# A change to a kernel

A Trainium2 kernel in raw Bass. Each change is traced through the code before it is run; then its result is given, and at the end why.

## The inputs

From the reference program:

~~~python
kernel_name = 'mk_flamingo_gated_d2_seqx_r4_9b6004'
~~~

The reference program's inputs, by name, type and shape:

~~~text
x: float32 [8, 256, 512]
ctx_2048: float32 [8, 256, 512]
g_xattn: float32 [2]
g_ffn: float32 [2]
L0_xattn_q_w: float32 [512, 512]
L0_xattn_q_b: float32 [512]
L0_xattn_k_w: float32 [512, 512]
L0_xattn_k_b: float32 [512]
L0_xattn_v_w: float32 [512, 512]
L0_xattn_v_b: float32 [512]
L0_xattn_k_img_w: float32 [512, 512]
L0_xattn_k_img_b: float32 [512]
L0_xattn_v_img_w: float32 [512, 512]
L0_xattn_v_img_b: float32 [512]
L0_xattn_o_w: float32 [512, 512]
L0_xattn_o_b: float32 [512]
L0_xattn_norm_q_w: float32 [512]
L0_xattn_norm_k_w: float32 [512]
L0_xattn_norm_k_img_w: float32 [512]
L0_ffn_w_gate: float32 [2048, 512]
L0_ffn_w_up: float32 [2048, 512]
L0_ffn_w_down: float32 [512, 2048]
L0_ffn_ln_weight: float32 [2048]
L1_xattn_Wq: float32 [512, 2048]
L1_xattn_Wk: float32 [512, 2048]
L1_xattn_Wv: float32 [512, 2048]
L1_xattn_Wo: float32 [2048, 512]
L1_ffn_ln1_w: float32 [512]
L1_ffn_ln2_w: float32 [512]
L1_ffn_kv_d_w: float32 [512, 128]
L1_ffn_q_d_w: float32 [512, 128]
L1_ffn_k_u_w: float32 [128, 256]
L1_ffn_v_u_w: float32 [128, 512]
L1_ffn_q_u_w: float32 [128, 256]
L1_ffn_rope_k_w: float32 [512, 256]
L1_ffn_rope_q_w: float32 [128, 256]
L1_ffn_o_w: float32 [512, 512]
L1_ffn_sh_gate: float32 [512, 256]
L1_ffn_sh_up: float32 [512, 256]
L1_ffn_sh_down: float32 [256, 512]
L1_ffn_r_gate: float32 [7, 512, 256]
L1_ffn_r_up: float32 [7, 512, 256]
L1_ffn_r_down: float32 [7, 256, 512]
L1_ffn_router_w: float32 [512, 7]
L1_ffn_router_b: float32 [7]
~~~

## The kernel

This version passes the check below. Parts that the changes do not touch are left out, as marked.

~~~python
from contextlib import ExitStack
import numpy as np
import concourse.bass as bass
from concourse import mybir
ALU = mybir.AluOpType
ACT = mybir.ActivationFunctionType
AX = mybir.AxisListType
F32 = mybir.dt.float32
F32R = mybir.dt.float32r
BF16 = mybir.dt.bfloat16
F16 = mybir.dt.float16
I32 = mybir.dt.int32
U32 = mybir.dt.uint32
P = 128
BATCH, SEQ, D = 8, 256, 512
TOK = BATCH * SEQ
TILES = TOK // P
TB = SEQ // P
C = D // P
NH = 16
# ... lines 21 to 36 left out
class Chain:
    def __init__(self, eng, sem, begun):
        self.eng, self.sem, self.begun, self.base, self.n = eng, sem, begun, 0, 0
    def turn(self, base):
        self.base, self.n = base, 0
# ... lines 42 to 44 left out
    def wait(self):
        self.eng.wait_ge(self.sem, self.base + self.n)
# ... lines 47 to 56 left out
class Picks:
    def __init__(self, nc, ctx):
        def sb(name, shape, dt=F32):
            return ctx.enter_context(nc.sbuf_tensor(f"picks_{name}", shape, dt, side="right"))
        self.pick, self.share, self.spread = sb("pick", [P, C, P], F32R), sb("share", [P, 2, D // NH]), sb("spread", [P, 2, P])
PER_WEIGHT = 8
class Handed:
    def __init__(self, nc, ctx, w_dram, banks):
        self.base = nc.sbuf_base
# ... lines 66 to 68 left out
        self.s_ps = banks
        self.w_dram = w_dram
        self.wq_dram = nc.dram_tensor("wq_scratch", (3, P, PER_WEIGHT * 1024), BF16, kind="Internal").ap()
class FirstTiles:
    F = 2048
    NB = F // 512
    def __init__(self, nc, ctx, handed, x_res):
# ... lines 76 to 80 left out
        banks = handed.s_ps[:, :, :, :].rearrange("p b t s -> p b (t s)")
        self.g_ps, self.u_ps, self.x_bank = banks[:, 0:2, :], banks[:, 2:4, :], banks[:, 3, :]
        def sem(name):
            return nc.alloc_semaphore(f"b_{name}")
# ... lines 85 to 88 left out
    def lay(self, base):
# ... lines 90 to 96 left out
        self.end = base
# ... lines 98 to 106 left out
        self.base = base
# ... lines 108 to 121 left out
    def find_x_scales(self, dve, chain, j):
        w_mean = self.handed.w_mean
        dve.wait_ge(self.xn_done, j * TB + TB)
        chain.step(dve.tensor_reduce(self.x_peak[:, :], self.xn[:, :, :], AX.X, ALU.max, apply_absolute_value=True))
# ... lines 126 to 137 left out
    def normalise(self, pool, j):
        pool.wait_ge(self.xt_ready, j)
        for t in range(TB):
            n = j * TB + t
            pool.tensor_tensor(self.xq[:, t, :], self.x_res[:, n, :], self.agg[:, n, 0:1].to_broadcast([P, D]), ALU.subtract).then_inc(self.centred, 1)
        for t in range(TB):
            n = j * TB + t
            pool.wait_ge(self.centred, n - 1)
            pool.tensor_tensor(self.xn[:, t, :], self.xq[:, t, :], self.rstd[:, n:n + 1].to_broadcast([P, D]), ALU.mult).then_inc(self.xn_done, 1)
# ... lines 147 to 187 left out
class Attention:
    def __init__(self, nc, ctx, tag, ident, units, s_ps):
        self.ident, self.units = ident[:, :], units
        def sb(name, shape, dt=F32):
            return ctx.enter_context(nc.sbuf_tensor(f"{tag}_{name}", shape, dt))
        self.prob = sb("prob", [P, 2, 4, SEQ])
        self.prob_hi, self.prob_lo = (sb(n, [P, TB, 4, SEQ], F32R) for n in ("prob_hi", "prob_lo"))
        self.neg_peak, self.mass, self.inv_mass = (sb(n, [P, 2, 4]) for n in ("neg_peak", "mass", "inv_mass"))
        self.s_ps = s_ps
        self.t_ps = ctx.enter_context(nc.psum_tensor(f"{tag}_t_ps", [P, TB, 512], F32))
        self.o_ps = ctx.enter_context(nc.psum_tensor(f"{tag}_o_ps", [P, 2, 512], F32))
        def sem(name):
            return nc.alloc_semaphore(f"{tag}_{name}")
        self.s_ready, self.peak_found, self.peak_done, self.exp_done = sem("s_ready"), sem("peak_found"), sem("peak_done"), sem("exp_done")
# ... lines 202 to 204 left out
    def scores(self, pe, b, u, q_of, k_of):
        n = b * self.units + u
        for j in range(4):
            if j % 2 == 0:
                pe.wait_ge(self.exp_done, 2 * n - 1 + j // 2 if u > 0 else 2 * n)
            mm = split_product(pe, self.s_ps[:, j, :], q_of(u, j), k_of(j), True, True)
            if j % 2 == 1:
                mm.then_inc(self.s_ready, 1)
    def find_peak(self, dve, b, u):
        n = b * self.units + u
        for half in range(2):
            js = slice(2 * half, 2 * half + 2)
            dve.wait_ge(self.s_ready, 2 * n + (half + 1))
            dve.tensor_reduce(self.neg_peak[:, u % 2, js], self.s_ps[:, js, :], AX.X, ALU.max, negate=True).then_inc(self.peak_done, 1)
    def exponentials(self, act, b, u):
        n = b * self.units + u
        act.wait_ge(self.t_ready, at(b, TB * self.units, TB * (u - 1)))
        for j in range(4):
            if j % 2 == 0:
                act.wait_ge(self.peak_done, 2 * n + (j // 2 + 1))
            ins = act.activation(self.prob[:, u % 2, j, :], self.s_ps[:, j, :], ACT.Exp, bias=self.neg_peak[:, u % 2, j:j + 1],
# ... lines 226 to 234 left out
    def normalise(self, pool, b, u):
        n = b * self.units + u
        for half in range(2):
# ... lines 238 to 240 left out
            pool.tensor_tensor(part, part, self.inv_mass[:, u % 2, js].unsqueeze(2).to_broadcast([P, 2, SEQ]), ALU.mult).then_inc(self.prob_done, 1)
    def turn(self, pe, b, u):
        n = b * self.units + u
        for j in range(4):
            if j % 2 == 0:
                pe.wait_ge(self.prob_done, 2 * n + (j // 2 + 1))
            for t in range(TB):
                if j == 0 and n > 0:
                    pe.wait_ge(self.turned_lo, TB * (n - 1) + t + 1)
                mm = pe.transpose(self.t_ps[:, t, j * P:(j + 1) * P], self.prob[:, u % 2, j, t * P:(t + 1) * P], self.ident)
# ... lines 251 to 276 left out
def image_attention(nc, x_res, ident, begun, x_dram, ctx_t, w_t, rows, gate, handed, picks, early, early_gate, early_ln):
    tag = "a"
    HD = D // NH
    SCALE = float(HD) ** -0.5
# ... lines 281 to 284 left out
    PIECE = 1024
# ... lines 286 to 289 left out
    with ExitStack() as ctx:
        def sb(name, shape, dt=F32):
            return ctx.enter_context(nc.sbuf_tensor(f"{tag}_{name}", shape, dt))
        def sem(name):
            return nc.alloc_semaphore(f"{tag}_{name}")
# ... lines 295 to 316 left out
        neg_peak = sb("neg_peak", [P, TB, P])
# ... lines 318 to 326 left out
        s_ps = handed.s_ps
# ... lines 328 to 338 left out
        blanked, picked, pick_done, spread_done = sem("blanked"), sem("picked"), sem("pick_done"), sem("spread_done")
# ... lines 340 to 343 left out
        s_ready, peak_done, st_ready, exp_done = sem("s_ready"), sem("peak_done"), sem("st_ready"), sem("exp_done")
# ... lines 345 to 389 left out
        def _(sp):
# ... lines 391 to 409 left out
            def load_piece(k):
# ... lines 411 to 416 left out
                cols = slice(n % PER_WEIGHT * PIECE, (n % PER_WEIGHT + 1) * PIECE)
                sp.dma_start(piece(k), handed.w_dram[n // PER_WEIGHT][:, cols]).then_inc(piece_in[r], 16)
            def store_piece(k):
                n = k - PIECES
                cols = slice(n % PER_WEIGHT * PIECE, (n % PER_WEIGHT + 1) * PIECE)
                sp.wait_ge(rounded, n + 1)
                sp.dma_start(handed.wq_dram[n // PER_WEIGHT][:, cols], piece(k).bitcast(BF16)[:, 0:PIECE]).then_inc(piece_out[buffer_of[k]], 16)
# ... lines 424 to 455 left out
        def _(pool):
# ... lines 457 to 473 left out
            pool.memset(neg_peak[:, :, :], 0.0).then_inc(blanked, 1)
            pool.memset(pick_f, 0.0).then_inc(blanked, 1)
            pool.memset(spread_f[:, :, :], 0.0).then_inc(blanked, 1)
            pool.memset(share[:, :, :], 1.0).then_inc(blanked, 1)
            pool.wait_ge(blanked, 4)
            for j in range(4):
                if j > 0:
                    pool.wait_ge(picked, C * j)
                for c in range(C):
                    pool.affine_select(out=pick_f[:, c, :], in_=pick_f[:, c, :], compare_op=ALU.not_equal, fill=1.0,
                                       base=-(HD * j + c), pattern=[[0, P]], channel_multiplier=1).then_inc(picked, 1)
            for r in range(2):
                for j in range(4):
                    mine = slice(HD * j, HD * (j + 1))
                    pool.affine_select(out=spread_f[:, r, mine], in_=spread_f[:, r, mine], compare_op=ALU.not_equal, fill=1.0,
                                       base=-(HD * j + r), pattern=[[0, HD]], channel_multiplier=1)
# ... lines 490 to 514 left out
        def _(pe):
# ... lines 516 to 520 left out
            def turned(of):
                def emit(bank):
                    for c in range(C):
                        mm = pe.transpose(bank[:, c * P:(c + 1) * P], of[:, c * P:(c + 1) * P], ident[:, :])
# ... lines 525 to 557 left out
            def turn_peaks(i):
                def emit(bank):
                    for t in range(TB):
                        mm = pe.transpose(bank[:, t * P:(t + 1) * P], neg_peak[:, t, :], ident[:, :])
                    return mm
                pe.wait_ge(peak_done, C * i + C)
                use("mt", i, emit)
            def scores(s, c):
# ... lines 566 to 570 left out
                else:
                    pe.wait_ge(peak_done, C * s + c)
                for t in range(TB):
                    tok = slice(t * P, (t + 1) * P)
                    for n, (q, k) in enumerate(((qt_hi, kt_lo), (qt_hi, kt_hi), (qt_lo, kt_hi))):
                        for j in range(4):
                            mine = slice(HD * j, HD * (j + 1))
                            mm = pe.matmul(s_ps[:, j, t, :], q[mine, c, tok], k[mine, c, :], start=n == 0, stop=n == 2)
                mm.then_inc(s_ready, 1)
            def turned_scores(i, c):
# ... lines 581 to 585 left out
                for t in range(TB):
                    tok = slice(t * P, (t + 1) * P)
                    for n, (k, q) in enumerate(((kt_lo, qt_hi), (kt_hi, qt_hi), (kt_hi, qt_lo))):
                        for j in range(4):
                            mine = slice(HD * j, HD * (j + 1))
                            pe.matmul(s_ps[:, j, t, :], k[mine, c, tok], q[mine, c, :], start=n == 0, stop=False)
                    for j in range(4):
                        mine = slice(HD * j, HD * (j + 1))
                        mm = pe.matmul(s_ps[:, j, t, :], pick[mine, c, :], peak_t[mine, :], start=False, stop=True)
                mm.then_inc(st_ready, 1)
            def weigh(i, c):
# ... lines 597 to 603 left out
                for t in range(TB):
                    for j in range(4):
                        head = slice((4 * c + j) * HD, (4 * c + j + 1) * HD)
                        mm = pe.matmul(o_ps[HD * j:HD * (j + 1), c % 2, :], v[:, i % 2, t, head], prob[:, n % 2, j, t, :],
                                       start=t == 0, stop=t == TB - 1)
                mm.then_inc(w_ready, 1)
            def masses(i, h, r):
                def emit(bank):
                    n = C * i + 2 * h + r
                    for t in range(TB):
                        for j in range(4):
                            mm = pe.matmul(bank[HD * j:HD * (j + 1), 0:SEQ], share[:, r, :], prob[:, n % 2, j, t, :],
# ... lines 616 to 638 left out
            pe.wait_ge(blanked, 4)
# ... lines 640 to 722 left out
        def _(act):
# ... lines 724 to 759 left out
            def exponentials(i, c):
# ... lines 761 to 770 left out
                for half in range(2):
                    js = slice(2 * half, 2 * half + 2)
                    act.activation(prob[:, n % 2, js], s_ps[:, js], ACT.Exp).then_inc(exp_done, 1)
# ... lines 774 to 874 left out
        def _(dve):
# ... lines 876 to 934 left out
            def low(name, s, t, to, high, done):
                dve.wait_ge(done, TB * s + t + 1)
                cols = slice(t * P, (t + 1) * P)
                dve.tensor_tensor(to[:, :, cols], chunks(bank_of(f"{name}{t}", s)), f32(high[:, :, cols]),
                                  ALU.subtract).then_inc(free_of(f"{name}{t}", s), 1)
            def find_peak(s, c):
                dve.wait_ge(s_ready, C * s + c + 1)
                if s > 0:
                    await_ready(dve, "mt", s - 1)
                dve.tensor_reduce(neg_peak[:, :, c::HD].rearrange("p t j -> p j t"), s_ps[:, :, :, :], AX.X, ALU.max,
                                  negate=True).then_inc(peak_done, 1)
# ... lines 946 to 964 left out
            def first_tiles():
                dve.tensor_copy(early.ident_h[:, :], ident[:, :]).then_inc(early.ident_done, 1)
# ... lines 967 to 972 left out
            def mean_magnitudes():
                await_ready(dve, "mean", 0)
                dve.tensor_reduce(total[:, :], bank_of("mean", 0)[:, 0:PIECES].rearrange("p (w k) -> p w k", w=3), AX.X,
# ... lines 976 to 1065 left out
def quantised_ffn(nc, x_res, ident, begun, handed, early, cross, cross_w, ctx_t):
# ... lines 1067 to 1070 left out
    with ExitStack() as ctx:
        def sb(name, shape, dt=F32):
            return ctx.enter_context(nc.sbuf_tensor(f"b_{name}", shape, dt))
        def sem(name):
            return nc.alloc_semaphore(f"b_{name}")
# ... lines 1076 to 1111 left out
        def _(pool):
            def weight(n, k):
# ... lines 1114 to 1116 left out
                cols = quarter(k)
                pool.tensor_tensor(hw[:, n % 2, cols], h[n % 2][:, cols], lnw[:, cols], ALU.mult).then_inc(hw_done, 1)
# ... lines 1119 to 1132 left out
        def _(pe):
# ... lines 1134 to 1153 left out
            for n in range(PERIODS):
# ... lines 1155 to 1162 left out
                if n == TILES:
                    pe.wait_ge(cross_xn, 1)
                    pe.wait_ge(early.sg_done, TILES * NB)
                    cross.turn_x(pe, 0, 0, ident)
                    cross.turn_x(pe, 1, 1, ident)
# ... lines 1168 to 1222 left out
        def _(dve):
# ... lines 1224 to 1231 left out
            def find_peak(n, half):
                dve.wait_ge(hw_done, n * NB + 2 * half + 2)
                chain.step(dve.tensor_reduce(h_peaks[:, n % 2, half:half + 1], hw[:, n % 2, half * F // 2:(half + 1) * F // 2], AX.X, ALU.max,
# ... lines 1235 to 1316 left out
class CrossHanded:
    def __init__(self, nc, ctx, base_of_w, banks):
        def sb(name, shape, dt=F32):
            return ctx.enter_context(nc.sbuf_tensor(f"bc_{name}", shape, dt, side="right"))
        def sem(name):
            return nc.alloc_semaphore(f"c_{name}")
# ... lines 1323 to 1326 left out
        self.both = at_offset("ctx", [P, 2, C, SEQ], F32R, self.base_of_context)
# ... lines 1328 to 1331 left out
        self.s_ps = banks[:, 2:4, :, :].rearrange("p b t s -> p (b t) s")
# ... lines 1333 to 1339 left out
        base = self.base = nc.sbuf_top
        def place(name, shape, dt, word):
            return nc.alloc_sbuf_tensor_at(f"bc_{name}", shape, dt, offset=base + 4 * word)
# ... lines 1343 to 1404 left out
    def turn_x(self, pe, n, t, ident):
        def emit(bank):
            for c in range(C):
                mm = pe.transpose(bank[:, c * P:(c + 1) * P], self.xn[:, t, c * P:(c + 1) * P], ident[:, :])
            return mm
        self.use(pe, n, emit)
    def heads(self, pe, n, w, hi, lo, k):
        def emit(bank):
            for h in range(2):
                cols = slice((2 * k + h) * P, (2 * k + h + 1) * P)
                for c in range(C):
                    mm = split_product(pe, bank[:, h * SEQ:(h + 1) * SEQ], (w[0][:, c, cols], w[1][:, c, cols]),
# ... lines 1417 to 1427 left out
    def inputs_low(self, dve, s, t, of, free):
        tok = slice(t * P, (t + 1) * P)
        dve.wait_ge(self.xt_hi_done, TB * s + t + 1)
        dve.tensor_tensor(self.xt_lo[:, :, tok], chunks(of), f32(self.xt_hi[:, :, tok]), ALU.subtract).then_inc(free, 1)
# ... lines 1432 to 1436 left out
def cross_attention(nc, x_res, ident, begun, handed, kept, ctx_t, w_t, gate, latent_w, latent_ln):
    HD = 2048 // NH
    GROUPS = NH // 4
    SCALE = float(HD) ** -0.5
# ... lines 1441 to 1445 left out
    with ExitStack() as ctx:
        def sb(name, shape, dt=F32):
            return ctx.enter_context(nc.sbuf_tensor(f"c_{name}", shape, dt))
        def sem(name):
            return nc.alloc_semaphore(f"c_{name}")
# ... lines 1451 to 1460 left out
        both, ctx_hi, ctx_lo, ctx_f = handed.both, handed.ctx_hi, handed.ctx_lo, handed.ctx_f
# ... lines 1462 to 1465 left out
        v_hi, v_lo = sb("v_hi", [P, TB, 4 * HD], F32R), sb("v_lo", [P, TB, 4 * HD], F32R)
# ... lines 1467 to 1471 left out
        att = Attention(nc, ctx, "c", ident, TB, handed.s_ps)
# ... lines 1473 to 1594 left out
        def _(pe):
# ... lines 1596 to 1629 left out
            def turn_x(s, t):
                pe.wait_ge(xn_done, s)
                handed.turn_x(pe, use_of[f"xt{t}", s], t, ident)
# ... lines 1633 to 1638 left out
            def weigh(s):
                await_free(pe, "f4", s)
                await_free(pe, "f5", s)
                att.weigh(pe, s, lambda j, t: (v_hi[:, t, j * HD:(j + 1) * HD], v_lo[:, t, j * HD:(j + 1) * HD]),
# ... lines 1643 to 1648 left out
            def turn_rows(t):
                pe.wait_ge(scaled, 1)
                def emit(bank):
                    for c in range(C):
                        mm = pe.transpose(bank[:, c * P:(c + 1) * P], rows[:, t, c * P:(c + 1) * P], ident[:, :])
# ... lines 1654 to 1787 left out
        def _(dve):
# ... lines 1789 to 1806 left out
            def turned_low():
                for t in range(TB):
                    cols = slice(t * P, (t + 1) * P)
                    dve.wait_ge(turned_hi_done, t + 1)
                    dve.tensor_tensor(xt_lo[:, :, cols], chunks(bank_of(f"d{t}", LAST)), f32(xt_hi[:, :, cols]),
# ... lines 1812 to 1884 left out
class ExpertHanded:
    def __init__(self, nc, ctx, late_base, expert_words):
        def sb(name, shape, dt=F32):
            return ctx.enter_context(nc.sbuf_tensor(f"el_{name}", shape, dt))
# ... lines 1889 to 1892 left out
        base = nc.sbuf_base + 4 * TB * D
        self.w_hi = nc.alloc_sbuf_tensor_at("el_w_hi", [P, expert_words], F32R, offset=base)
        self.raw = nc.alloc_sbuf_tensor_at("el_raw", [P, expert_words], F32, offset=base + 4 * expert_words)
# ... lines 1896 to 1908 left out
def latent_attention(nc, x_res, h_res, h_sq, ident, begun, handed, picks, w_dram, rope_dram, late, expert_dram, expert_rows):
    HD = D // NH
    RD = HD // 2
    HALF = NH * RD
    SCALE = float(HD) ** -0.5
    BANKS, PROBS = 3, 3
    FIRST = TILES - TB
    CAUSAL = SEQ + P
    WIDTHS = (("kv_d", C * P), ("q_d", C * P), ("k_u", HALF), ("q_u", 2 * HALF), ("v_u", D), ("rope_k", C * HALF), ("o", C * D))
    W = sum(n for _, n in WIDTHS)
    LAT, UPW = range(2)
    PART = C * D // 2
    OUT, REST = range(2)
    with ExitStack() as ctx:
        def sb(name, shape, dt=F32):
            return ctx.enter_context(nc.sbuf_tensor(f"d_{name}", shape, dt))
        def sem(name):
            return nc.alloc_semaphore(f"d_{name}")
        v = sb("v", [P, 2, TB, D])
        a = sb("a", [P, TB, D])
        raw = sb("raw", [P, PART])
        at_f = sb("at_f", [P, C, SEQ])
        kf, qf = sb("kf", [P, TB, NH, HD]), sb("qf", [P, TB, NH, HD])
        first_out = [sb(n, [P, PART], F32R) for n in ("first_out_hi", "first_out_lo")]
# ... lines 1933 to 1939 stand in the diff
        rot = sb("rot", [P, 2, NH, RD])
        qt_hi, qt_lo = sb("qt_hi", [P, C, SEQ], F32R), sb("qt_lo", [P, C, SEQ], F32R)
        kt_hi, kt_lo = sb("kt_hi", [P, C, SEQ], F32R), sb("kt_lo", [P, C, SEQ], F32R)
        o_hi, o_lo = sb("o_hi", [P, C, SEQ], F32R), sb("o_lo", [P, C, SEQ], F32R)
        o_f, inv_mass = sb("o_f", [P, 2, SEQ]), sb("inv_mass", [P, SEQ])
        pick, share, spread_f = picks.pick, picks.share, picks.spread
        neg_peak = sb("neg_peak", [P, TB, P])
        peak_t = sb("peak_t", [P, SEQ], F32R)
        s_ps = ctx.enter_context(nc.psum_tensor("d_s_ps", [P, 4, 512], F32))
        o_ps = ctx.enter_context(nc.psum_tensor("d_o_ps", [P, 2, SEQ], F32))
        ring = ctx.enter_context(nc.psum_tensor("d_ring", [P, BANKS, 512], F32))
        query_places = handed.late_hi, handed.late_lo
        parts = {"rope_k": [w[:, 0:PART] for w in query_places]}
        halves = [[w[:, :].rearrange("p (c n) -> p c n", c=C // 2) for w in first_out],
                  [w[:, PART:].rearrange("p (c n) -> p c n", c=C // 2) for w in query_places]]
        for k, names in ((LAT, WIDTHS[0:2]), (UPW, WIDTHS[2:5])):
            at_col = 0
            for name, n in names:
                parts[name] = [w[k][:, at_col:at_col + n] for w in (handed.latent_hi, handed.latent_lo)]
                at_col += n
        for name in ("kv_d", "q_d", "rope_k"):
# ... lines 1961 to 1967 stand in the diff
        products, first_products, q_rotated, k_rotated = sem("products"), sem("first_products"), sem("q_rotated"), sem("k_rotated")
        kt_hi_done, qt_hi_done = sem("kt_hi_done"), sem("qt_hi_done")
        s_ready, peak_done, st_ready, exp_done, cut_done, w_ready = (
            sem(n) for n in ("s_ready", "peak_done", "st_ready", "exp_done", "cut_done", "w_ready"))
        o_raw_done, o_hi_done, o_lo_done, squared = (sem(n) for n in ("o_raw_done", "o_hi_done", "o_lo_done", "squared"))
        gain_done = sem("gain_done")
        shared_in, small_in, shared_hi_done = sem("shared_in"), sem("small_in"), [sem(f"shared_hi_done{k}") for k in range(2)]
        UP = 2 * (late.raw.shape[1] // 3)
        block = ctx.enter_context(nc.Block())
        def here(s):
            return 0 <= s < BATCH
        TURNS = range(-1, BATCH)
        PLACES = (("lq", 1), ("lk", 1), ("mt", 0), ("q0", 1), ("q1", 1), ("k0", 1), ("k1", 1), ("m0", 0), ("v0", 1),
                  ("qt0", 1), ("qt1", 1), ("n0", 0),
                  ("kt0", 1), ("kt1", 1), ("m1", 0), ("xt0", 2), ("xt1", 2), ("n1", 0), ("v1", 1), ("o0", 0), ("o1", 0))
        use_of = {}
        for i in TURNS:
            for name, ahead in PLACES:
                if here(i + ahead) and not (i + ahead == 0 and name in ("xt0", "xt1", "lq", "lk")):
                    use_of[name, i + ahead] = len(use_of)
        def bank_of(name, s):
# ... lines 1989 to 2014 left out
        def _(pool):
# ... lines 2016 to 2022 left out
            def rotate(name, s, t, of, rotated):
                n = 4 * s + (0 if name == "q" else 2) + t - (TB if s > 0 else 0)
                cos, sin = (rope[:, m, t, :].unsqueeze(1).to_broadcast([P, NH, RD]) for m in range(2))
# ... lines 2026 to 2030 left out
                            pool.wait_ge(q_rotated, TB)
                        else:
                            pool.wait_ge(k_rotated, TB * s)
                    elif name == "q" or t == 0:
                        pool.wait_ge(q_rotated, TB * s + (1 if name == "q" else TB))
                    else:
                        pool.wait_ge(k_rotated, TB * s + 1)
                pool.tensor_tensor(rot[:, 0], x, cos, ALU.mult)
                pool.tensor_tensor(rot[:, 1, :, 0:RD // 2], x[:, :, RD // 2:], sin[:, :, 0:RD // 2], ALU.mult)
                pool.tensor_tensor(rot[:, 1, :, RD // 2:], x[:, :, 0:RD // 2], sin[:, :, RD // 2:], ALU.mult).then_inc(products, 1)
                pool.wait_ge(products, n + 1)
                pool.tensor_tensor(x, rot[:, 0], rot[:, 1], ALU.add).then_inc(rotated, 1)
            def cut(i, c):
                n = C * i + c
                pool.wait_ge(exp_done, 2 * n + 2)
                for t in range(TB):
                    block = prob[:, n % PROBS, :, t * SEQ:t * SEQ + P]
                    ins = pool.affine_select(out=block, in_=block, compare_op=ALU.is_ge, fill=0.0, base=0,
                                             pattern=[[0, 4], [1, P]], channel_multiplier=-1)
                ins.then_inc(cut_done, 1)
            def output_low(i, h):
# ... lines 2052 to 2061 stand in the diff
                now, nxt = here(i), here(i + 1)
                if nxt:
                    rotate("q", i + 1, 0, qf, q_rotated)
                if now:
                    cut(i, 0)
                if nxt:
                    rotate("q", i + 1, 1, qf, q_rotated)
                if now:
                    cut(i, 1)
                if nxt and now:
                    rotate("k", i + 1, 0, kf, k_rotated)
                if now:
                    cut(i, 2)
                if nxt and now:
                    rotate("k", i + 1, 1, kf, k_rotated)
                if now:
                    cut(i, 3)
                    output_low(i, 0)
                if here(i + 2):
                    inputs_low(i + 2)
                if i == -1:
# ... lines 2083 to 2087 left out
        def _(pe):
# ... lines 2089 to 2093 left out
            def turn(name, s, of):
                bank = claim(name, s)
                for c in range(C):
                    mm = pe.transpose(bank[:, c * P:(c + 1) * P], of[:, c * P:(c + 1) * P], ident[:, :])
# ... lines 2098 to 2111 left out
            def from_latents(n, t, w, bank):
                tok = slice(t * P, (t + 1) * P)
                return split_product(pe, bank, (lat_hi[:, n, tok], lat_lo[:, n, tok]), w, True, True)
# ... lines 2115 to 2132 left out
            def turn_keys(s, t):
                pe.wait_ge(k_rotated, TB * s + t + 1)
                turn(f"kt{t}", s, heads(kf, t))
            def turn_peaks(i):
                pe.wait_ge(peak_done, C * i + C)
                bank = claim("mt", i)
                for t in range(TB):
                    mm = pe.transpose(bank[:, t * P:(t + 1) * P], neg_peak[:, t, :], ident[:, :])
                mm.then_inc(ring_ready, 1)
            def scores(s, c):
                if c == 0:
                    if s > 0:
                        pe.wait_ge(exp_done, 2 * C * s)
                    for name in ("kt0", "kt1", "qt0", "qt1"):
                        await_free(pe, name, s)
                else:
                    pe.wait_ge(peak_done, C * s + c)
                for t in range(TB):
                    tok = slice(t * P, (t + 1) * P)
                    cols = slice(t * P, t * P + SEQ)
# ... lines 2153 to 2164 stand in the diff
                else:
                    pe.wait_ge(exp_done, 2 * (C * i + c))
                for t in range(TB - 1, -1, -1):
                    tok = slice(t * P, (t + 1) * P)
                    cols = slice(t * P, t * P + SEQ)
                    for n, (k, q) in enumerate(((kt_lo, qt_hi), (kt_hi, qt_hi), (kt_hi, qt_lo))):
                        for j in range(4):
                            mine = slice(HD * j, HD * (j + 1))
                            pe.matmul(s_ps[:, j, cols], k[mine, c, tok], q[mine, c, :], start=n == 0, stop=False)
                    for j in range(4):
                        mine = slice(HD * j, HD * (j + 1))
                        mm = pe.matmul(s_ps[:, j, cols], pick[mine, c, :], peak_t[mine, :], start=False, stop=True)
                mm.then_inc(st_ready, 1)
            def weigh(i, c):
                n = C * i + c
                if c == 0:
                    await_free(pe, "v0", i)
                    await_free(pe, "v1", i)
                if c % 2 == 0 and n > 0:
                    pe.wait_ge(o_raw_done, n // 2)
                pe.wait_ge(cut_done, n + 1)
                for t in range(TB):
                    for j in range(4):
                        head = slice((4 * c + j) * HD, (4 * c + j + 1) * HD)
                        mm = pe.matmul(o_ps[HD * j:HD * (j + 1), c % 2, t * P:], v[:, (i + 1) % 2, t, head],
                                       prob[:, n % PROBS, j, t * SEQ:SEQ + t * P], start=t == 0, stop=t == TB - 1)
                mm.then_inc(w_ready, 1)
            def masses(i, h):
                bank = claim(f"m{h}", i)
                for r in range(2):
                    n = C * i + 2 * h + r
                    for t in range(TB):
                        for j in range(4):
                            mm = pe.matmul(bank[HD * j:HD * (j + 1), t * P:SEQ], share[:, r, :], prob[:, n % PROBS, j, t * SEQ:SEQ + t * P],
# ... lines 2199 to 2215 left out
            pe.wait_ge(blanked, 2)
            for i in TURNS:
# ... lines 2218 to 2236 left out
                    turned_scores(i, 2)
                    weigh(i, 1)
                    masses(i, 0)
                if nxt:
                    values(i + 1, 0)
                if now:
                    turned_scores(i, 3)
                    weigh(i, 2)
                if nxt:
                    turn_queries(i + 1, 0)
                    turn_queries(i + 1, 1)
                if now:
                    inverses(i, 0)
                if nxt:
                    turn_keys(i + 1, 0)
                    turn_keys(i + 1, 1)
                if now:
                    weigh(i, 3)
                    masses(i, 1)
                if after and now:
# ... lines 2257 to 2264 stand in the diff
                    turn_inputs(1, 1)
                if now:
                    inverses(i, 1)
                    if i == 0:
                        pe.wait_ge(w_lo_done[OUT], 1)
                        pe.wait_ge(w_lo_done[REST], 1)
                    outputs(i, 0, 0)
                if nxt:
                    scores(i + 1, 1)
                if now:
                    outputs(i, 1, 0)
                if nxt:
                    values(i + 1, 1)
                    scores(i + 1, 2)
                if now:
                    outputs(i, 0, 1)
                    outputs(i, 1, 1)
                if i == -1:
                    latents("lq", 1)
                    latents("lk", 1)
# ... lines 2285 to 2287 left out
        def _(act):
# ... lines 2289 to 2332 left out
            def exponentials(i, c):
# ... lines 2334 to 2339 left out
                for half in range(2):
                    js = slice(2 * half, 2 * half + 2)
                    act.activation(prob[:, n % PROBS, js], s_ps[:, js, 0:CAUSAL], ACT.Exp, scale=SCALE).then_inc(exp_done, 1)
# ... lines 2343 to 2358 left out
            def shared_high(k):
                cols = slice(k * UP, UP if k == 0 else None)
# ... lines 2361 to 2363 left out
                act.activation(late.w_hi[:, cols], late.raw[:, cols], ACT.Copy).then_inc(shared_hi_done[k], 1)
# ... lines 2365 to 2425 left out
                    square(i, 0)
                    square(i, 1)
        @block.vector
        def _(dve):
            chain = Chain(dve, steps, begun)
            def scale_inputs(s):
                dve.wait_ge(y_done, TB if s == 1 else TB * s + TB)
                if s > 1:
                    await_ready(dve, "xt1", s - 1)
                if s * TB == FIRST:
                    dve.wait_ge(scales_done, 1)
                for t in range(TB):
                    n = s * TB + t
                    dve.scalar_tensor_tensor(a[:, t, :], h_res[:, n, :], ratio[:, n:n + 1], ln[:, :], ALU.mult, ALU.mult).then_inc(a_done, 1)
            def latent_low(name, s):
                dve.wait_ge(lat_hi_done, 2 * s - (1 if name == "lq" else 0))
                n = name == "lq"
                dve.tensor_tensor(lat_lo[:, n, :], bank_of(name, s)[:, 0:SEQ], f32(lat_hi[:, n, :]), ALU.subtract).then_inc(free_of(name, s), 1)
            def low(name, s, t, to, high, done):
                dve.wait_ge(done, TB * s + t + 1)
                cols = slice(t * P, (t + 1) * P)
# ... lines 2447 to 2457 stand in the diff
                    await_ready(dve, f"n{1 - h}", i - 1 + h)
                dve.reciprocal(inv_mass[:, :], bank_of(f"m{h}", i)[:, 0:SEQ]).then_inc(free_of(f"m{h}", i), 1)
            def divide(i, h):
                await_ready(dve, f"n{h}", i)
                dve.wait_ge(o_raw_done, 2 * i + h + 1)
                dve.tensor_tensor(o_f[:, :, :], o_f[:, :, :], bank_of(f"n{h}", i).rearrange("p (r q) -> p r q", r=2),
                                  ALU.mult).then_inc(free_of(f"n{h}", i), 1)
            def add_to_y(i, t):
                await_ready(dve, f"o{t}", i)
                y = h_res[:, i * TB + t, :]
                dve.tensor_tensor(y, bank_of(f"o{t}", i), y, ALU.add).then_inc(free_of(f"o{t}", i), 1)
            def add_h(i):
                dve.wait_ge(gain_done, 1)
                for t in range(TB):
                    n = i * TB + t
                    await_free(dve, f"o{t}", i)
                    dve.scalar_tensor_tensor(x_res[:, n, :], h_res[:, n, :], late.gain[:, 0:1], x_res[:, n, :], ALU.mult, ALU.add)
            def rotate_first(t):
                cos, sin = (rope[:, m, t, :].unsqueeze(1).to_broadcast([P, NH, RD]) for m in range(2))
                x, part = kf[:, t, :, RD:], a[:, t, :].rearrange("p (m h r) -> p m h r", m=2, h=NH)
                await_free(dve, f"k{t}", 0)
                dve.tensor_tensor(part[:, 0], x, cos, ALU.mult)
                dve.tensor_tensor(part[:, 1, :, 0:RD // 2], x[:, :, RD // 2:], sin[:, :, 0:RD // 2], ALU.mult)
                dve.tensor_tensor(part[:, 1, :, RD // 2:], x[:, :, 0:RD // 2], sin[:, :, RD // 2:], ALU.mult).then_inc(first_products, 1)
                dve.wait_ge(first_products, t + 1)
                dve.tensor_tensor(x, part[:, 0], part[:, 1], ALU.add).then_inc(k_rotated, 1)
            def shared_low():
# ... lines 2485 to 2492 stand in the diff
            for i in TURNS:
                now, nxt, after = here(i), here(i + 1), here(i + 2)
                if nxt and now:
                    latent_low("lq", i + 1)
                    latent_low("lk", i + 1)
                if after and now:
                    scale_inputs(i + 2)
                if i == 0:
                    for n in range(FIRST, TILES):
                        handed.tile_stats(dve, x_res, n).then_inc(stats_done, 1)
                    dve.wait_ge(stats_done, TB)
                    handed.find_row_scales(dve, chain, FIRST, TILES).then_inc(scales_done, 1)
                if i == BATCH - 1:
                    add_h(i - 1)
                    dve.wait_ge(squared, FIRST)
                    late.find_rstd(dve, chain, h_sq, 0, FIRST)
                    await_ready(dve, "v1", i)
                    dve.wait_ge(small_in, 4 * 16)
                    late.normalise(dve, h_res, 0)
                    late.normalise(dve, h_res, 1)
                if now:
# ... lines 2514 to 2544 left out
def expert_ffn(nc, x_res, h_res, h_sq, ident, begun, early, w_dram, out, rows_dram):
    ROUTED = w_dram.shape[0] - 1
    I = w_dram.shape[2] // (3 * C)
    IC = I // P
    W = w_dram.shape[2]
    UP = 2 * C * I
    SLOTS = 8
# ... lines 2552 to 2562 left out
    with ExitStack() as ctx:
        def sb(name, shape, dt=F32):
            return ctx.enter_context(nc.sbuf_tensor(f"e_{name}", shape, dt))
        def at_top(name, shape, dt=F32):
            return ctx.enter_context(nc.sbuf_tensor(f"e_{name}", shape, dt, side="right"))
        def sem(name):
            return nc.alloc_semaphore(f"e_{name}")
        prob, first, second, mask, tot, run_a = (at_top(n, [P, TILES, SLOTS]) for n in ("prob", "first", "second", "mask", "tot", "run_a"))
# ... lines 2571 to 2603 left out
        before, ones, row_no = (raw[:, 1, k * P:(k + 1) * P] for k in range(2, 5))
# ... lines 2605 to 2617 left out
        mask_done, placed, expert_done, halves_done, col_hot, col_valued, valued_done, met_ready, slots_done, shares_valued = (
            sem(n) for n in ("mask_done", "placed", "expert_done", "halves_done", "col_hot", "col_valued", "valued_done", "met_ready",
# ... lines 2620 to 2676 left out
        def _(pool):
# ... lines 2678 to 2680 left out
            pool.affine_select(out=before[:, :], in_=ones[:, :], compare_op=ALU.is_gt, fill=0.0, base=0,
# ... lines 2682 to 2684 left out
            pool.iota(unit_no[:, :], [[1, MOST]], base=0, channel_multiplier=0, allow_small_or_imprecise_dtypes=True)
            pool.iota(row_no[:, :], [[1, P]], base=0, channel_multiplier=0, allow_small_or_imprecise_dtypes=True)
            pool.iota(col_no[:, :], [[1, COLS]], base=0, channel_multiplier=0, allow_small_or_imprecise_dtypes=True)
            pool.iota(pair_no[:, :], [[1, PT]], base=0, channel_multiplier=0, allow_small_or_imprecise_dtypes=True)
            pool.iota(lane[:, :], [[0, 1]], base=1, channel_multiplier=1, allow_small_or_imprecise_dtypes=True)
            pool.iota(blank_row[:, :], [[0, MOST], [P, TB]], base=TOK + 1, channel_multiplier=1,
# ... lines 2691 to 2693 left out
            pool.tensor_tensor(valued[:, :, 0, :], in_col, pair_no[:, :].unsqueeze(2).to_broadcast([P, PT, COLS]),
# ... lines 2695 to 2728 left out
        def _(pe):
            def turn(b):
# ... lines 2731 to 2733 left out
                for t in range(TB):
                    for c in range(C):
                        mm = pe.transpose((t_ps, d_ps)[b % 2][:, t, c * P:(c + 1) * P], r[:, b % 2, t, c * P:(c + 1) * P], ident[:, :])
# ... lines 2737 to 2745 left out
            def turn_back(b):
# ... lines 2747 to 2749 left out
                for t in range(TB):
                    mm = pe.transpose(u_ps[:, b % 2, t * P:(t + 1) * P], prob_t[:, b % 2, t * P:(t + 1) * P], ident[:, :])
                mm.then_inc(pt_ready, 1)
            def find_places():
                pe.wait_ge(mask_done, 1)
                pe.wait_ge(before_done, 1)
                pe.wait_ge(rt_done, TB * BATCH)
                picked = mask[:, :, :].rearrange("p n e -> p (n e)")
# ... lines 2758 to 2768 left out
            def turn_rows(n):
# ... lines 2770 to 2775 left out
                for t in range(TB):
                    for c in range(C):
                        mm = pe.transpose(t_ps[:, t, c * P:(c + 1) * P], gathered(j)[:, t, c * P:(c + 1) * P], ident[:, :])
                mm.then_inc(xt_ready, 1)
            def up(n):
# ... lines 2781 to 2790 left out
                for ps, side, ready in ((g_ps, w[0], g_ready), (u_ps, w[1], u_ready)):
                    for k in range(IC):
                        for c in range(C):
                            cols = slice(k * P, (k + 1) * P)
                            mm = split_product(pe, ps[:, n % 2, k * SEQ:(k + 1) * SEQ], (side[0][:, c, cols], side[1][:, c, cols]),
                                               (hi[:, c, :], lo[:, c, :]), c == 0, c == C - 1)
                    mm.then_inc(ready, 1)
            def down(n):
# ... lines 2799 to 2808 left out
                for t in range(TB):
                    for k in range(IC):
                        tok = slice(t * P, (t + 1) * P)
                        mm = split_product(pe, d_ps[:, t, :], (act_hi[:, n % 2, k, tok], act_lo[:, n % 2, k, tok]),
# ... lines 2813 to 2922 left out
        def _(dve):
# ... lines 2924 to 2939 left out
            def spread(x):
                return x[:, :].unsqueeze(2).to_broadcast([P, TILES, SLOTS])
# ... lines 2942 to 2944 left out
            def choose():
                dve.wait_ge(prob_in, BATCH)
                dve.wait_ge(numbered, 1)
                for value, hot_one in ((best, first), (next_best, second)):
                    step(dve.tensor_reduce(value[:, :], prob[:, :, :], AX.X, ALU.max))
                    step(dve.tensor_tensor(place[:, :, :], prob[:, :, :], spread(value), ALU.is_equal))
                    step(dve.tensor_tensor(place[:, :, :], place[:, :, :], rank[:, :, :], ALU.mult))
                    step(dve.tensor_reduce(spot[:, :], place[:, :, :], AX.X, ALU.max))
# ... lines 2953 to 2955 left out
                dve.tensor_tensor(mask[:, :, :], first[:, :, :], second[:, :, :], ALU.add).then_inc(mask_done, 1)
# ... lines 2957 to 2963 left out
            def lay_out():
# ... lines 2965 to 2976 left out
                step(dve.scalar_tensor_tensor(tot[:, :, :], bases[:, :].unsqueeze(1).to_broadcast([P, TILES, SLOTS]), float(SEQ),
# ... lines 2978 to 2981 left out
                dve.tensor_reduce(dest[:, 0:TILES], run_a[:, :, :], AX.X, ALU.add)
                step(dve.tensor_reduce(dest[:, TILES:], run_b[:, :, :], AX.X, ALU.add))
# ... lines 2984 to 2987 left out
                step(dve.tensor_tensor(passed[:, :, :], last[:, 0:ROUTED].unsqueeze(1).to_broadcast([P, MOST, ROUTED]),
                                       unit_no[:, :].unsqueeze(2).to_broadcast([P, MOST, ROUTED]), ALU.is_le))
                step(dve.tensor_reduce(expert_f[:, :], passed[:, :, :], AX.X, ALU.add))
                dve.tensor_scalar(expert[:, :], expert_f[:, :], float(ROUTED - 1), 1.0, ALU.min, ALU.add).then_inc(expert_done, 1)
            def hot_columns():
                dve.wait_ge(halves_done, 1)
                dve.tensor_tensor(in_col, high_f[:, :].unsqueeze(2).to_broadcast([P, PT, COLS]),
                                  col_no[:, :].unsqueeze(1).to_broadcast([P, PT, COLS]), ALU.is_equal).then_inc(col_hot, 1)
                dve.tensor_tensor(in_unit, low_f[:, :].unsqueeze(2).to_broadcast([P, PT, P]),
                                  row_no[:, :].unsqueeze(1).to_broadcast([P, PT, P]), ALU.is_equal).then_inc(unit_hot, 1)
            def slot_rows():
# ... lines 2999 to 3001 left out
                dve.tensor_scalar(late[:, :], met[:, 0, :], float(TILES), float(TOK), ALU.is_ge, ALU.mult)
# ... lines 3003 to 3021 left out
            def value_shares():
                for k in range(3):
                    dve.tensor_tensor(valued[:, :, 2 + k, :], in_col, parts[:, k, :].unsqueeze(2).to_broadcast([P, PT, COLS]),
# ... lines 3025 to 3119 left out
def decoder(nc, a, out):
    with ExitStack() as ctx:
        x_res = ctx.enter_context(nc.sbuf_tensor("x_res", [P, TILES, D], F32))
        ident = ctx.enter_context(nc.sbuf_tensor("ident", [P, P], F32))
        begun = ctx.enter_context(nc.semaphore("begun"))
        blank = ctx.enter_context(nc.semaphore("blank"))
        with nc.Block() as block:
            @block.gpsimd
            def _(pool):
                pool.memset(ident[:, :], 0.0).then_inc(blank, 1)
                pool.wait_ge(blank, 1)
                pool.affine_select(out=ident[:, :], in_=ident[:, :], compare_op=ALU.not_equal, fill=1.0, base=0,
                                   pattern=[[-1, P]], channel_multiplier=1).then_inc(begun, 1)
        kept = nc.dram_tensor("kept_scratch", (2, BATCH, P, 2 * C * SEQ), F32R, kind="Internal").ap()
        with ExitStack() as bc:
            picks, abc = Picks(nc, bc), bc.enter_context(ExitStack())
            banks = abc.enter_context(nc.psum_tensor("abc_banks", [P, 4, TB, SEQ], F32))
            with ExitStack() as ab:
                handed = Handed(nc, ab, a["b_w"], banks)
                early = FirstTiles(nc, ab, handed, x_res)
                with nc.cleanup_on_exit():
                    image_attention(nc, x_res, ident, begun, a["x"], a["ctx_t"], a["a_w"], a["a_rows"], a["g_xattn0"], handed, picks, early,
                                    a["g_ffn0"], a["b_ln"])
                cross = CrossHanded(nc, bc, handed.base, banks)
                with nc.cleanup_on_exit():
                    quantised_ffn(nc, x_res, ident, begun, handed, early, cross, a["c_w"], a["ctx_t"])
            with nc.cleanup_on_exit():
                cross_attention(nc, x_res, ident, begun, cross, kept, a["ctx_t"], a["c_w"], a["g_xattn1"], a["d_w"], a["d_ln"])
# ... lines 3148 to 3150 left out
            late = ExpertHanded(nc, ctx, cross.base, a["e_w"].shape[2])
            with nc.cleanup_on_exit():
                latent_attention(nc, x_res, h_res, h_sq, ident, begun, cross, picks, a["d_w"], a["rope"], late, a["e_w"][0],
                                 (a["e_ln"], a["router"], a["g_ffn1"], a["router_b"]))
        rows_dram = nc.dram_tensor("rows_scratch", (TOK, D), F32, kind="Internal").ap()
        with nc.cleanup_on_exit():
            expert_ffn(nc, x_res, h_res, h_sq, ident, begun, late, a["e_w"], out, rows_dram)
# ... lines 3158 to 3204 left out
~~~

## The check

Each version is built for the chip and then run in the instruction-level simulator with its race detector on. The run must end, and the outputs must be finite and agree with the reference within bounds. A version can fail by a data race, a semaphore race, a deadlock, NaN or inf, wrong values, a read of memory that it has not written, or a refusal by the build. The simulator fills memory that was never written with NaN and refuses most reads of bytes that still belong to an earlier tile.

## Change 1, to the kernel above

~~~diff
--- before.py
+++ after.py
@@ -1933,7 +1933,7 @@
         prob = sb("prob", [P, PROBS, 4, CAUSAL])
         ln, shift, ratio = handed.ln, handed.shift, handed.ratio
         rope = sb("rope_sb", [P, 2, TB, RD])
-        mask_f, mask, ident_b = sb("mask_f", [P, P]), sb("mask", [P, P], BF16), sb("ident_b", [P, P], BF16)
+        mask = sb("mask", [P, P])
         junk = sb("junk", [P, D], BF16)
         at_hi, at_lo = handed.xt_hi, handed.xt_lo
         lat_hi, lat_lo = handed.lat_hi, handed.lat_lo
@@ -1961,7 +1961,7 @@
             parts[name] = [w.rearrange("p (c n) -> p c n", c=C) for w in parts[name]]
         rope_in = sem("rope_in")
         w_in, w_hi_done, w_lo_done = ([sem(f"{n}{k}") for k in range(2)] for n in ("w_in", "w_hi_done", "w_lo_done"))
-        blanked, masked, mask_done = (sem(n) for n in ("blanked", "masked", "mask_done"))
+        blanked, masked, cut_scores = sem("blanked"), sem("masked"), sem("cut_scores")
         stats_done, steps, scales_done, y_done, a_done = (sem(n) for n in ("stats_done", "steps", "scales_done", "y_done", "a_done"))
         ring_ready, ring_free = sem("ring_ready"), [sem(f"ring_free{n}") for n in range(BANKS)]
         at_f_done, at_hi_done, at_lo_done, lat_hi_done = (sem(n) for n in ("at_f_done", "at_hi_done", "at_lo_done", "lat_hi_done"))
@@ -2052,10 +2052,10 @@
                 pool.wait_ge(o_hi_done, 2 * i + h + 1)
                 pool.tensor_tensor(o_lo[:, 2 * h:2 * h + 2, :], o_f[:, :, :], f32(o_hi[:, 2 * h:2 * h + 2, :]),
                                    ALU.subtract).then_inc(o_lo_done, 1)
-            pool.memset(mask_f[:, :], 0.0).then_inc(blanked, 1)
+            pool.memset(mask[:, :], 0.0).then_inc(blanked, 1)
             pool.memset(neg_peak[:, :, :], 0.0).then_inc(blanked, 1)
             pool.wait_ge(blanked, 2)
-            pool.affine_select(out=mask_f[:, :], in_=mask_f[:, :], compare_op=ALU.is_ge, fill=-1e30, base=0,
+            pool.affine_select(out=mask[:, :], in_=mask[:, :], compare_op=ALU.is_ge, fill=-1e30, base=0,
                                pattern=[[-1, P]], channel_multiplier=1).then_inc(masked, 1)
             pool.wait_ge(rope_in, 16)
             for i in TURNS:
@@ -2153,12 +2153,8 @@
                     for n, (q, k) in enumerate(((qt_hi, kt_lo), (qt_hi, kt_hi), (qt_lo, kt_hi))):
                         for j in range(4):
                             mine = slice(HD * j, HD * (j + 1))
-                            pe.matmul(s_ps[:, j, cols], q[mine, c, tok], k[mine, c, :], start=n == 0, stop=n == 2)
-                for t in range(TB):
-                    for j in range(4):
-                        mm = pe.matmul(s_ps[:, j, 2 * t * P:(2 * t + 1) * P], ident_b[:, :], mask[:, :], start=False, stop=True,
-                                       skip_group_check=True)
-                mm.then_inc(s_ready, 1)
+                            mm = pe.matmul(s_ps[:, j, cols], q[mine, c, tok], k[mine, c, :], start=n == 0, stop=n == 2)
+                    mm.then_inc(s_ready, 1)
             def turned_scores(i, c):
                 if c == 0:
                     await_free(pe, "mt", i)
@@ -2257,8 +2253,6 @@
                     turn_inputs(i + 2, 0)
                     turn_inputs(i + 2, 1)
                 if nxt:
-                    if i == -1:
-                        pe.wait_ge(mask_done, 1)
                     scores(i + 1, 0)
                 if i == -1:
                     turn_inputs(1, 0)
@@ -2447,11 +2441,19 @@
                 dve.tensor_tensor(to[:, :, cols], chunks(bank_of(f"{name}{t}", s)), f32(high[:, :, cols]),
                                   ALU.subtract).then_inc(free_of(f"{name}{t}", s), 1)
             def find_peak(s, c):
-                dve.wait_ge(s_ready, C * s + c + 1)
+                n = C * s + c
                 if s > 0:
                     await_ready(dve, "mt", s - 1)
+                masks = mask[:, :].unsqueeze(1).to_broadcast([P, 4, P])
+                dve.wait_ge(s_ready, TB * n + 1)
+                dve.tensor_tensor(s_ps[:, :, 0:P], s_ps[:, :, 0:P], masks, ALU.add).then_inc(cut_scores, 1)
+                dve.wait_ge(cut_scores, TB * n + 1)
                 dve.tensor_reduce(neg_peak[:, 0, c::HD], s_ps[:, :, 0:P], AX.X, ALU.max, negate=True)
-                dve.tensor_reduce(neg_peak[:, 1, c::HD], s_ps[:, :, P:P + SEQ], AX.X, ALU.max, negate=True).then_inc(peak_done, 1)
+                dve.wait_ge(s_ready, TB * n + 2)
+                diagonal = s_ps[:, :, 2 * P:CAUSAL]
+                dve.tensor_tensor(diagonal, diagonal, masks, ALU.add).then_inc(cut_scores, 1)
+                dve.wait_ge(cut_scores, TB * n + 2)
+                dve.tensor_reduce(neg_peak[:, 1, c::HD], s_ps[:, :, P:CAUSAL], AX.X, ALU.max, negate=True).then_inc(peak_done, 1)
             def invert(i, h):
                 await_ready(dve, f"m{h}", i)
                 if 2 * i + h > 0:
@@ -2485,8 +2487,6 @@
                 dve.wait_ge(shared_hi_done[0], 1)
                 dve.tensor_tensor(late.w_lo[:, 0:UP], late.raw[:, 0:UP], f32(late.w_hi[:, 0:UP]), ALU.subtract)
             dve.wait_ge(masked, 1)
-            dve.tensor_copy(mask[:, :], mask_f[:, :])
-            dve.tensor_copy(ident_b[:, :], ident[:, :]).then_inc(mask_done, 1)
             dve.wait_ge(rope_in, 16)
             rotate_first(0)
             rotate_first(1)
~~~

### Trace

1. The diff, hunk by hunk.
 - Hunk 1: `mask_f`, BF16 `mask` and BF16 `ident_b` become one F32 SBUF buffer `mask` [128,128].
 - Hunk 2: semaphore `mask_done` goes and `cut_scores` is added.
 - Hunk 3: Pool's memset and `affine_select` target `mask`; increments of `blanked` and `masked` are unchanged.
 - Hunk 4: in PE `scores`, the eight mask matmuls per call go, and `s_ready` is incremented inside the t loop (2 per call instead of 1).
 - Hunk 5: PE's wait on `mask_done` at i == -1 goes.
 - Hunk 6: DVE `find_peak` adds `mask` in place into `s_ps` columns 0:128 and 256:384, with waits on `s_ready` and `cut_scores`.
 - Hunk 7: DVE's two copies and the `mask_done` increment go.

2. Hunks 1 and 3: who writes `mask` before DVE reads it? Pool does `pool.memset(mask[:, :], 0.0)`, waits `blanked` at 2, then `affine_select` on it increments `masked`. DVE has `dve.wait_ge(masked, 1)` before `for i in TURNS`, hence before any `find_peak` in that loop. The mask keeps 0 where p - f >= 0 and puts -1e30 elsewhere, which is the causal triangle for query p and key f. Space shrinks: 512+256+256 bytes become 512 per partition. This closes.

3. Hunks 2, 5 and 7: the removed semaphore. `mask_done` had one increment (the `ident_b` copy) and one printed wait (PE at i == -1); both go together. The wait guarded `mask` and `ident_b` as PE operands, which PE no longer reads. `scores` for s = 0 still does `await_free` on kt0, kt1, qt0, qt1 before reading its operands. No printed wait is left without an increment.

4. Counts of `s_ready`. Call (s, c) is number n = 4s + c and now gives 2 increments, one after each t.
 - First call, n = 0: 1 after t = 0, 2 after t = 1; DVE waits for 1, then 2.
 - Middle, s = 3, c = 2, n = 14: values 29 and 30; DVE waits for 29 and 30.
 - Last, s = 7, c = 3, n = 31: values 63 and 64; the waits agree.
 `cut_scores` is DVE's own: the add of step t raises it to 2n + t + 1, and the following wait asks for exactly that. The read after write between add and reduce on DVE therefore has a semaphore. Only PE increments `s_ready`, so one increment sequence meets each wait. No semaphore race here.

5. Could these waits form a cycle? PE in `scores(s, c)` with c > 0 waits `peak_done` at 4s + c, raised at the end of `find_peak(s, c-1)`. That DVE function needs both `s_ready` increments of its own call, which PE makes without waiting on DVE in between. The `mt` wait moves ahead of the `s_ready` wait, but both already preceded the first DVE instruction of the function. No cycle follows.

6. Legality of the adds. `s_ps[:, :, 0:P]` is [128,4,128] F32; `masks` is the same shape, broadcast from SBUF. One tensor input is in PSUM and the output is 4-byte PSUM, which VectorE may write. Partitions start at 0 for all operands. The second add on `2 * P:CAUSAL`, columns 256:384, has the same shape. Legal.

7. The values. For t = 0, `cols` is 0:256; for t = 1 it is 128:384. Columns 128:256 of t = 0 (keys all in the future) are overwritten by t = 1's `start=n == 0`. So tile 0's valid scores are 0:128, and tile 1's are 128:384 with its diagonal at 256:384. The adds hit 0:128 and 256:384, as the removed matmuls did with `2 * t * P`. The reduces take 0:128 and 128:384. The `start` of t = 1 clears written-bits over the bank but keeps data, so 0:128 still holds tile 0's products, and no later matmul of the call accumulates there. Values would be right if the accesses were ordered.

8. Now the order of PE and DVE between t = 0 and t = 1. `s_ps` is [P, 4, 512] F32: 512 × 4 = 2048 bytes per j, so each j is one whole bank. Columns 0:128, 128:256 and 256:384 of one j all lie in the same bank. The matmuls contract over 32 rows, but q's `tok` gives 128 output partitions, so all four quadrants are written.
 PE order for n = 0: twelve matmuls of t = 0 into columns 0:256 of the four banks, then `mm.then_inc(s_ready, 1)`, then at once twelve matmuls of t = 1 into columns 128:384 of the same four banks. The printed t loop has no `wait_ge` between the two trips.
 DVE: `dve.wait_ge(s_ready, TB * n + 1)` passes at 1, after t = 0 only. Then `dve.tensor_tensor(s_ps[:, :, 0:P], s_ps[:, :, 0:P], masks, ALU.add)` reads and writes all four banks, and the reduce on 0:P reads all four again.
 Does anything hold t = 1 until these are done, or hold the DVE until t = 1 is done? `cut_scores` is waited on by DVE alone. `peak_done` is first awaited by PE at the next call. DVE's second wait, `TB * n + 2`, comes after the add and the reduce. Neither direction is ordered.

9. Do disjoint columns save it? The Trainium skill's PSUM page says that a TensorE write together with a VectorE read or write on one bank and 32-partition quadrant is a collision even with disjoint columns, that hardware does not arbitrate, and that colliding reads and writes lose data. The guard must be by bank and quadrant. Here bank and quadrants are the same, so disjoint columns do not help. Before the diff, `s_ready` rose once, after every matmul of the call, so DVE entered the banks with PE finished.

10. The rest of `find_peak`: the second add waits for `TB * n + 2`, so all of this call's PE writes are complete, and the diagonal add and reduce are ordered. The next writer, `scores(s, c+1)` or `turned_scores` through `turn_peaks`, waits on `peak_done`, which follows the last reduce on DVE's FIFO queue. These later accesses close.

11. Weighing. Mask contents, counts, shapes and waits at the call boundaries hold. The fault is the first add and reduce of `find_peak` running unordered with t = 1's matmuls in the same four banks, from the first call n = 0 and on every call. Twelve matmuls stand right behind the increment that releases DVE, so an overlap is to be expected on the first turn. Wrong values could follow on hardware, but the unordered bank access comes first, so the forecast is a bank conflict reported as a data race.

Verdict before the run: it fails with a data race (chance of passing: 6 in 100).

### Result

The version failed with a data race.

~~~text
PsumBankConflict: PSUM bank conflict (core 0): DVE READ(d_s_ps) and the earlier PE WRITE(d_s_ps) both use PSUM bank 0, partitions 0-31, and nothing orders them: the earlier instruction is PE instruction #11229 and engine DVE is only synchronized with PE instructions through #11220.
Prior Instruction I-20656 :  PE Matmult out=[dt.float32@d_s_ps_set+128:[[2048, 128], [1, 256]]] in=[dt.float32r@d_kt_hi_set:[[1024, 32], [1, 256]], dt.float32r@d_qt_lo_set+128:[[1024, 32], [1, 128]]] start_tensor_calc=False stop_tensor_calc=True tile_size=(32, 128) tile_position=(0, 0) 
Current Instruction I-24929 : DVE TensorTensor wait:S[d_s_ready]>=1 out=[dt.float32@d_s_ps_set:[[2048, 128], [512, 4], [1, 128]]] in=[dt.float32@d_s_ps_set:[[2048, 128], [512, 4], [1, 128]], dt.float32@d_mask_set:[[128, 128], [0, 4], [1, 128]]] op=AluOpType.add  update:S[d_cut_scores]++1
~~~

## Trying a fix

Step 8 found this: `s_ready` >= 1 synchronizes DVE through PE #11220, the last t = 0 matmul. #11229 is the ninth of t = 1, j = 0 with `qt_lo`, in bank 0. The repair must signal once, after both trips; no early release can work within shared banks.

~~~diff
--- before.py
+++ after.py
@@ -2155,5 +2155,5 @@
                             mine = slice(HD * j, HD * (j + 1))
                             mm = pe.matmul(s_ps[:, j, cols], q[mine, c, tok], k[mine, c, :], start=n == 0, stop=n == 2)
-                    mm.then_inc(s_ready, 1)
+                mm.then_inc(s_ready, 1)
             def turned_scores(i, c):
                 if c == 0:
@@ -2446,9 +2446,8 @@
                     await_ready(dve, "mt", s - 1)
                 masks = mask[:, :].unsqueeze(1).to_broadcast([P, 4, P])
-                dve.wait_ge(s_ready, TB * n + 1)
+                dve.wait_ge(s_ready, n + 1)
                 dve.tensor_tensor(s_ps[:, :, 0:P], s_ps[:, :, 0:P], masks, ALU.add).then_inc(cut_scores, 1)
                 dve.wait_ge(cut_scores, TB * n + 1)
                 dve.tensor_reduce(neg_peak[:, 0, c::HD], s_ps[:, :, 0:P], AX.X, ALU.max, negate=True)
-                dve.wait_ge(s_ready, TB * n + 2)
                 diagonal = s_ps[:, :, 2 * P:CAUSAL]
                 dve.tensor_tensor(diagonal, diagonal, masks, ALU.add).then_inc(cut_scores, 1)
~~~

PE raises `s_ready` after all 24 matmuls of a call, and DVE waits for n + 1, from 1 to 32. Every DVE access to the four banks then follows PE's writes, while `peak_done` holds back the next ones. `cut_scores` still rises twice per call and its waits agree. The F32 mask and the DVE adds stay. The remaining risk is a fault in the values or in a left-out reader that the race hid; it looks small. Chance of passing: 90 in 100.

The patched version passed the check.

The pass confirms that one increment per call with `n + 1` orders both trips before DVE, in the simulator and not on a chip. It cures the fault, keeps the F32 mask and the adds, and gives up the early start on tile 0. Two words of the cause go too far: "must signal once" (a wait for `TB * n + 2` ahead of the first add also orders them) and "no early release can work" (it could, if PE waited before t = 1 for DVE's first reduce).

## Why change 1 failed

The deciding rule is the one on the Trainium skill's PSUM page: guard by bank × quadrant, not by address. Before the change, the single `s_ready` increment after all of a call's matmuls kept DVE out of the banks until PE had finished writing them. On a chip, overlapping accesses can end in error 1004 with lost or wrong data (not run).

The trace in hindsight. Steps 8 and 9 decided it and hold: one bank per j, no wait between the t trips, and the bank × quadrant rule. The failing run stopped at the first add, so it left steps 5, 7 and 10 untested; step 5 also leans on the left-out body of `await_ready` for the "mt" wait, and step 10, like the fix's claim about the next writes, leans on that of `await_free`, through which `turned_scores` follows `turn_peaks`. The patched version ended with values within bounds. That is weak evidence for the mask's exact contents and columns: `neg_peak` enters `turned_scores` as a shift per query, and `cut` zeroes the future keys separately.

To carry over. When a semaphore increment moves inside a loop so that VectorE can start early on PSUM, check whether the remaining matmuls write the same bank and quadrants with no wait that orders them against VectorE's accesses; disjoint columns do not separate them.
